# A change to a kernel

A Trainium2 kernel in Tile. Each change is traced through the code before it is run; then its result is given, and at the end why.

## The inputs

From the reference program:

~~~python
kernel_name = 'mk_conv_seq_d4_conv_nchw256_6ddeb5'
~~~

The reference program's inputs, by name, type and shape:

~~~text
x: float32 [16, 256, 28, 28]
L0_conv_weights: float32 [256, 256, 3, 3]
L0_conv_gamma: float32 [256]
L0_conv_beta: float32 [256]
L1_conv_a_move: float32 [256]
L1_conv_a_alpha1: float32 [256]
L1_conv_a_alpha2: float32 [256]
L1_conv_a_w: float32 [256, 256, 3, 3]
L1_conv_a_bn1: float32 [4, 256]
L1_conv_a_bn2: float32 [4, 256]
L1_conv_a_scale: float32 [256]
L1_conv_a_se_w1: float32 [32, 256]
L1_conv_a_se_b1: float32 [32]
L1_conv_a_se_w2: float32 [256, 32]
L1_conv_a_se_b2: float32 [256]
L1_conv_f_move: float32 [256]
L1_conv_f_alpha2: float32 [256]
L1_conv_f_w: float32 [256, 256]
L1_conv_f_bn1: float32 [4, 256]
L1_conv_f_bn2: float32 [4, 256]
L1_conv_f_scale: float32 [256]
L1_conv_f_se_w1: float32 [32, 256]
L1_conv_f_se_b1: float32 [32]
L1_conv_f_se_w2: float32 [256, 32]
L1_conv_f_se_b2: float32 [256]
L2_conv_w1: float32 [256, 256, 3, 3]
L2_conv_w2: float32 [256, 256, 3, 3]
L2_conv_g1: float32 [256]
L2_conv_b1: float32 [256]
L2_conv_g2: float32 [256]
L2_conv_b2: float32 [256]
L2_conv_g3: float32 [256]
L2_conv_b3: float32 [256]
L2_conv_a1: float32 [256]
L2_conv_a2: float32 [256]
L2_conv_a3: float32 [256]
L3_conv_Wq: float32 [64, 256]
L3_conv_Wk: float32 [64, 256]
L3_conv_Wv: float32 [64, 256]
L3_conv_Wp: float32 [256, 64]
~~~

## The kernel

This version passes the check below. Parts that the changes do not touch are left out, as marked.

~~~python
from contextlib import ExitStack
import concourse.bass as bass
import concourse.tile as tile
from concourse import mybir
from concourse.masks import make_identity
from concourse._compat import with_exitstack
F32 = mybir.dt.float32
FR = mybir.dt.float32r
BF16 = mybir.dt.bfloat16
I16 = mybir.dt.int16
I32 = mybir.dt.int32
AF = mybir.ActivationFunctionType
ALU = mybir.AluOpType
AX = mybir.AxisListType
ET = mybir.EngineType
PSUM = bass.MemoryType.PSUM
P = 128
B = 16
S = 28
N = S * S
HN = N // 2
HR = S // 2
K9 = 256 * 9
MC = 112
GN, GC = N // 4, MC // 4
NC_ = N // MC
EPS = 1e-5
PACK = 4095.0
SAFE = 3.2e6
ROUND = 1.5 * 2**23
LIMIT = 1e18
VECS = (
# ... lines 33 to 38 left out
def conv_seq_kernel(tc: tile.TileContext, d: dict, out: bass.AP):
    again = forward(tc, d, out, False)
    with tc.If(again > 0):
        forward(tc, d, out, True)
@with_exitstack
def forward(ctx: ExitStack, tc: tile.TileContext, d: dict, out: bass.AP, careful: bool):
    nc = tc.nc
    V, A, T = nc.vector, nc.scalar, nc.tensor
    const = ctx.enter_context(tc.tile_pool(name="const", bufs=1))
    wpool = ctx.enter_context(tc.tile_pool(name="wpool", bufs=1))
    small = ctx.enter_context(tc.tile_pool(name="small", bufs=3))
    xpool = ctx.enter_context(tc.tile_pool(name="xpool", bufs=1))
    dram = ctx.enter_context(tc.tile_pool(name="dram", bufs=1, space=bass.MemoryType.DRAM))
    vec = const.tile([P, len(VECS), 2], F32, name="vec")
    nc.gpsimd.dma_start(out=vec, in_=d["vecs"])
    def pv(name):
        return vec[:, VECS.index(name), :]
    ones = const.tile([P, 1], F32, name="ones")
    nc.gpsimd.memset(ones, 1.0)
    def float_pads(pool, tag):
        t = pool.tile([P, 2, 2, S + 2, S + 2], FR, tag=tag, name="fpads")
        for i in (0, S + 1):
            nc.gpsimd.memset(t[:, :, :, i:i + 1, :].bitcast(F32), 0.0)
            nc.gpsimd.memset(t[:, :, :, :, i:i + 1].bitcast(F32), 0.0)
        return t
    CHUNKS = [(k, g) for g in range(3) for k in range(2)]
    rounding, unrounding = (const.tile([P, 1], F32, name=n) for n in ("rounding", "unrounding"))
    for t, c in ((rounding, ROUND), (unrounding, -ROUND)):
        nc.gpsimd.memset(t, c)
    doubts = const.tile([P, 8 * B + 6], F32, name="doubts")
    nc.gpsimd.memset(doubts, 0.0)
    def vtile(name):
        return const.tile([P, 2], F32, name=name)
    def tt(o, a, b, op):
        V.tensor_tensor(o, a, b, op)
        return o
    def rsqrt(name, v, half=None):
        r, t = (const.tile(list(v.shape), F32, name=name + q) for q in ("_r", "_t"))
        A.activation(t, v, AF.Sqrt)
        V.reciprocal(r, t)
        tt(t, r, r, ALU.mult)
        if half is not None:
            tt(r, r, half, ALU.mult)
        else:
            V.tensor_scalar(r, r, -0.5, None, ALU.mult)
        tt(t, t, v, ALU.mult)
        V.scalar_tensor_tensor(r, t, -3.0, r, ALU.add, ALU.mult)
        return r
    class Moments:
        def __init__(self, name, early, late, early_count):
            self.parts = const.tile([P, 2, early, 6], F32, tag="parts", name=name + "_parts")
            self.fin = const.tile([P, 2, 3 + 6 * late], F32, name=name + "_fin")
            self.mv = const.tile([P, 2, 2], F32, name=name + "_mv")
            self.early, self.count, self.name = early, float(early_count), name
        def part(self, at, k):
            return self.parts[:, k, at, :] if at < self.early else self.fin[:, k, 6 * (at - self.early) + 3:][:, 0:6]
        def gather(self):
            nc.gpsimd.memset(self.fin[:, :, 0:1], self.count)
            for k in range(2):
                V.bn_aggr(self.fin[:, k, 1:3], self.parts[:, k].rearrange("p c s -> p (c s)"))
            V.tensor_scalar(self.fin[:, :, 2:3], self.fin[:, :, 2:3], self.count, None, ALU.mult)
        def doubt(self, out):
            n = 0
            for p in (self.parts[:, 0].rearrange("p c s -> p (c s)"), self.fin[:, 0, 3:]):
                p = p.rearrange("p (c s) -> p c s", s=3)
                q = out[:, n:n + p.shape[1]]
                n += p.shape[1]
                nc.gpsimd.tensor_tensor(q, p[:, :, 1], p[:, :, 1], ALU.mult)
                nc.gpsimd.tensor_tensor(q, q, p[:, :, 0], ALU.mult)
                nc.gpsimd.tensor_tensor(q, q, p[:, :, 2], ALU.add)
                nc.gpsimd.tensor_scalar(q, q, 1.0 / SAFE, None, ALU.mult)
        def __call__(self):
            for k in range(2):
                V.bn_aggr(self.mv[:, k, :], self.fin[:, k, :])
            return self.mv[:, :, 0], self.mv[:, :, 1]
    def norm(name, moments, gamma, beta, sf=None, then=lambda r: None):
        half, e = vtile(name + "_half"), vtile(name + "_e")
        V.tensor_scalar(half, gamma, -0.5, None, ALU.mult)
# ... lines 117 to 130 left out
    def load_taps(pool, src, k, g, tag="st", bufs=2):
        st = pool.tile([P, 3, 256], F32, tag=tag, name="st", bufs=bufs)
        nc.sync.dma_start(out=st, in_=src[k, :, 3 * g:3 * g + 3, :])
        return st
    def packed_weights(pool, **kw):
        return pool.tile([P, 6, 3, P], FR, name="wpk", **kw)
    class Step:
        def __init__(self, load, work):
            self.load, self.work = load, work
    def load_ahead(steps, n, now=True):
        for s in steps[:n] if now else ():
            s.load()
        return [lambda s=s, t=t: (s.work(), t.load() if t else None)[0] for s, t in zip(steps, steps[n:] + [None] * n)]
    def sign_weights(pool, dst, src, total, acc, stage=("st", 2), tmp=None, ab_tag="rn", sg=("sg", 1)):
        sts = {}
        tmp = tmp or pool
        def load(k, g):
            if (k, g) not in sts:
                sts[k, g] = load_taps(pool, src, k, g, *stage)
        def sign(k, g):
            st = sts[k, g]
            n = CHUNKS.index((k, g))
            t = tmp.tile([P, 3, 256], BF16, tag=sg[0], name="sg", bufs=sg[1])
            A.activation(t, st, AF.Sign, saturate=False)
            return lambda: V.scalar_tensor_tensor(
                dst[:, n], t[:, :, P:], PACK, t[:, :, 0:P], ALU.mult, ALU.add
            )
        def add_up(k, g):
            st = sts.pop((k, g))
            ab = tmp.tile([P, 256], F32, tag=ab_tag, name="ab", bufs=4 if ab_tag == "rn" else 2)
            V.tensor_reduce(ab, st.rearrange("p t o -> p o t"), AX.X, ALU.add, apply_absolute_value=True)
            return lambda: total_up(k, g, ab)
        def total_up(k, g, ab):
            part = acc.tile([P, 2], F32, tag="sm", name="sumabs")
            for mo in range(2):
                T.matmul(part[:, mo:mo + 1], lhsT=ab[:, mo * P:(mo + 1) * P], rhs=ones, start=True, stop=True)
            if k == 0 and g == 0:
                V.tensor_scalar(total, part, 1.0 / K9, None, ALU.mult)
            else:
                V.scalar_tensor_tensor(total, part, 1.0 / K9, total, ALU.mult, ALU.add)
        return [[Step(lambda c=c: load(*c), lambda c=c, f=f: f(*c)) for c in CHUNKS] for f in (sign, add_up)]
    def both(first, second):
        def work(f, s):
            rest = f.work(), s.work()
            return lambda: [r() for r in rest]
        return [Step(f.load, lambda f=f, s=s: work(f, s)) for f, s in zip(first, second)]
    def split2(dsts, st):
        V.tensor_scalar(st, st, -1.0, 1.0, ALU.max, ALU.min)
        A.copy(dsts[0], st)
        tt(dsts[1], st, dsts[0].bitcast(F32), ALU.subtract)
    def sign_layer(pads, w, temp, sign, post, steps, moments, together=1):
# ... lines 182 to 184 left out
        size = 6 // groups
        def products(*js):
            for j in js:
                pss[j] = conv_ps()
            for n, (k, g) in enumerate(CHUNKS):
                for j in js:
                    for t in range(3):
# ... lines 192 to 197 left out
                        )
        def apart(j):
            for g in range(groups):
                t, ab, ps = temp("t1"), temp(), pss[j][:, g, :HN]
                A.activation(t, ps, AF.Identity, bias=rounding, scale=1.0 / PACK)
                A.activation(ab[:, 1], t, AF.Identity, bias=unrounding)
                V.scalar_tensor_tensor(ab[:, 0], ab[:, 1], -PACK, ps, ALU.mult, ALU.add)
                if g == 0:
                    abs_[j] = ab
                else:
                    tt(abs_[j], abs_[j], ab, ALU.add)
        def sign_image(i):
            for r0, r1 in ((0, HR + 1), (HR + 1, S)) if i < together else ((0, S),):
                sign(i, slice(r0, r1), lambda k: inner(pads[:, i % 2], k, r0, r1))
# ... lines 212 to 231 left out
    def inner(pad, k, r0=0, r1=S):
        return pad[:, k, 1 + r0:1 + r1, 1:S + 1]
    def img(ap):
        return ap.rearrange("p (a b) -> p a b", b=S)
    def combine(name, a, f, c=0.0):
        v = vtile(name)
        V.tensor_scalar(v, a, f, c, ALU.mult, ALU.add)
        return v
    def halves_moments(name):
        return Moments(name, 2 * B - 3, 3, (2 * B - 3) * HN)
    sf0, sf1, sf2 = vtile("sf0"), vtile("sf1"), vtile("sf2")
    w0 = packed_weights(wpool, tag="wa")
    n0d = [dram.tile([P, 2, N], I16, name=f"n0d_{b}") for b in range(B)]
    x2d = [dram.tile([P, 2, N], F32, name=f"x2d_{b}") for b in range(B)]
    x2 = [None] * B
    def room_x2(b, pool=xpool, bufs=3):
        x2[b] = pool.tile([P, 2, N], F32, tag="x2", name=f"x2_{b}", bufs=bufs)
    def load_x2(b, *room):
        room_x2(b, *room)
        nc.sync.dma_start(out=x2[b], in_=x2d[b])
    with tc.tile_pool(name="ps_conv", bufs=3, space=PSUM) as psc, \
            tc.tile_pool(name="ps_sm", bufs=2, space=PSUM) as pss:
        def conv_ps():
            return psc.tile([P, 2, 512], F32, tag="cv", name="cv")
        idle = const.tile([P, 512], BF16, name="idle")
        def keep_busy(n):
            ps = pss.tile([P, 512], F32, tag="sm", name="unused")
            for _ in range(n):
                tc.keep_in_program_order(T.matmul(ps, lhsT=idle[:, 0:P], rhs=idle, start=True, stop=True))
        with tc.tile_pool(name="ph1", bufs=1) as ph:
            fpads = float_pads(ph, "vs")
            xs, ns = [None] * B, [None] * B
            def load_x(b, integers=False, rows=((0, S),)):
                if not xs[b]:
                    xs[b] = ph.tile([P, 2, N], F32, tag="xs", name=f"xs{b}", bufs=4)
                for r0, r1 in rows:
                    n = slice(r0 * S, r1 * S)
                    nc.sync.dma_start(out=xs[b][:, :, n], in_=d["x"][b][:, :, n])
                if integers:
                    ns[b] = ph.tile([P, 2, N], I16, tag="n", name=f"n{b}", bufs=2)
                    nc.sync.dma_start(out=ns[b], in_=n0d[b])
            def sign0(b, rows, out):
                for k in range(2):
                    A.activation(out(k), img(xs[b][:, k, :])[:, rows], AF.Sign, saturate=False)
                if rows.stop == S and b + 3 < B:
                    load_x(b + 3)
            def temp(tag=None):
                if tag:
                    return ph.tile([P, HN], F32, tag=tag, name=tag, bufs=2)
                return ph.tile([P, 2, HN], F32, tag="rn", name="ab", bufs=4)
            signs, sums_ = sign_weights(ph, w0, d["w0"], sf0, pss, ("yu", 6), sg=("t1", 2))
            top, bottom = ((0, HR + 1),), ((HR + 1, S),)
            load_x(0, rows=top)
            signs[0].load()
            load_x(0, rows=bottom)
            for step in signs[1:]:
                step.load()
            load_x(1, rows=top + bottom)
            load_x(2)
            A.activation(small.tile([P, 1], F32, tag="mv", name="root"), ones, AF.Sqrt)
            for step in signs:
                step.work()()
            nc.gpsimd.memset(idle, 0.0)
            pads = [const.tile([P, 2, S + 2, S + 2], BF16, tag=f"pad{i}", name=f"pad{i}") for i in range(2)]
            for p in pads:
                nc.gpsimd.memset(p, 0.0)
            w1 = [ph.tile([P, 2, 3, 4, 256], FR, name=f"w1_{i}") for i in range(2)]
            fw = [ph.tile([P, 2, 256], FR, name=f"fw_{i}") for i in range(2)]
            def w1_step(k, c):
                sts = []
                def load():
                    sts.append(xpool.tile([P, 3, 256], F32, tag="x2", name="st", bufs=3))
                    nc.sync.dma_start(out=sts[0], in_=d["w1"][k, :, c::3, :])
                def work():
                    st = sts[0]
                    V.tensor_scalar(st, st, -1.0, 1.0, ALU.max, ALU.min)
                    t = ph.tile([P, 3, 256], F32, tag="rn", name="asm", bufs=4)
                    a, s, m = (t[:, i, :] for i in range(3))
                    tt(a, st[:, 0, :], st[:, 2, :], ALU.add)
                    tt(s, a, st[:, 1, :], ALU.add)
                    tt(m, a, st[:, 1, :], ALU.subtract)
                    for u, (w, f) in enumerate(((st[:, 0, :], 1.0), (s, 0.5), (m, 0.5), (st[:, 2, :], -1.0))):
                        hi, lo = (x[:, k, c, u, :] for x in w1)
                        A.activation(hi, w, AF.Copy, scale=f)
                        V.scalar_tensor_tensor(lo, w, f, hi.bitcast(F32), ALU.mult, ALU.subtract)
                return Step(load, work)
            def fw_step():
                sts = []
                def load():
                    sts.append(xpool.tile([P, 3, 256], F32, tag="x2", name="stf", bufs=3))
                    nc.sync.dma_start(out=sts[0][:, 0:2, :], in_=d["fw"])
                return Step(load, lambda: split2(fw, sts[0][:, 0:2, :]))
            bns = [vec[:, VECS.index(f"{q}_bn1_0"):VECS.index(f"{q}_bn2_3") + 1, :] for q in "af"]
            s_bn, c_bn = (const.tile([P, 4, 2], F32, name=q) for q in ("s_bn", "c_bn"))
# ... lines 326 to 329 left out
            mix_x, mix_y, mix_c = (const.tile([P, 2, 2], F32, name=n) for n in ("mix_x", "mix_y", "mix_c"))
            w_1, w_2, b_1 = (ph.tile(sh, F32, name=n) for sh, n in (([P, 2, P], "se1"), ([P, 256], "se2"), ([64, 1], "seb")))
            for t in (w_1, w_2):
                nc.gpsimd.memset(t, 0.0)
            def constants():
# ... lines 335 to 337 left out
                v = const.tile([P, 4, 2], F32, name="v_bn")
# ... lines 339 to 368 left out
            def post0(j, ab):
                b, h = divmod(j, 2)
                if h == 0:
                    ns[b] = ph.tile([P, 2, N], I16, tag="n", name=f"n{b}", bufs=2)
                for mo in range(2):
                    V.bn_stats(mom.part(j, mo), ab[:, mo])
                A.copy(ns[b][:, :, h * HN:(h + 1) * HN], ab)
                if h == 1:
                    nc.gpsimd.dma_start(out=n0d[b], in_=ns[b])
# ... lines 378 to 383 left out
            hidden = [ph.tile([P, 2], F32, name=f"hidden{i}") for i in range(3)]
# ... lines 385 to 388 left out
            def hidden_sums(p):
                ps = pss.tile([P, 2], F32, tag="sm", name="hid")
                for k in range(2):
                    T.matmul(ps, lhsT=w_1[:, k, :], rhs=p[:, :, k], start=(k == 0), stop=(k == 1))
                return [ps[32 * g:32 * g + 32, g:g + 1] for g in range(2)]
            def gate_bias():
                for g, h in enumerate(hidden_sums(mix_c)):
                    rows = slice(32 * g, 32 * g + 32)
                    tt(b_1[rows], h, b_1[rows], ALU.add)
            vs = ph.tile([P, 2, 4, 2, HR, S + 2], FR, tag="vs", name="vs")
            sums = {}
            def sums_of(t):
                if t not in sums:
                    sums[t] = [small.tile([P, 2, 2], F32, tag=q, name=f"{q}{t}", bufs=4) for q in ("sx", "sy")]
                    for g in range(2):
                        if not 0 <= t - 1 - g < B:
                            for v in sums[t]:
                                nc.gpsimd.memset(v[:, g], 0.0)
                return sums[t]
            def full(tag, name, bufs):
                return ph.tile([P, N], F32, tag=tag, name=name, bufs=bufs)
            def relu_neg(ap, bias=0.0, scale=-1.0, apart=False):
                r = full("rn", "rn", 4)
                for i in range(2) if apart else (slice(0, 2),):
                    A.activation(
                        r if len(ap.shape) == 2 else halves(r)[:, i], ap if len(ap.shape) == 2 else ap[:, i], AF.Relu,
                        bias=bias, scale=scale,
                    )
                return r
            def enter(b, k, sc):
                x = xs[b][:, k, :]
                V.scalar_tensor_tensor(
                    x, ns[b][:, k, :], sc[:, k:k + 1], x, ALU.mult, ALU.add,
                    accum_out=sums_of(b + 1)[0][:, 0, k:k + 1],
                )
            def sign1(b, k):
                A.activation(
                    inner(pads[b % 2], k), img(xs[b][:, k, :]), AF.Sign, bias=zb1[:, k:k + 1], saturate=False
                )
            def transform(b, u, k=slice(0, 2)):
                rows = pads[b % 2].rearrange("p k (i two) c -> p k two i c", two=2)
                e, o = rows[:, :, 0], rows[:, :, 1]
                e0, e1, o0, o1 = e[:, :, 0:HR], e[:, :, 1:HR + 1], o[:, :, 0:HR], o[:, :, 1:HR + 1]
                x, y, op = (
                    (e0, e1, ALU.subtract), (o0, e1, ALU.add), (e1, o0, ALU.subtract), (o0, o1, ALU.subtract)
                )[u]
                tt(vs[:, b % 2, u, k], x[:, k], y[:, k], op)
            rx = {}
            def residual_a(b, k):
                rx[k] = relu_neg(xs[b][:, k, :], nbi0[:, k:k + 1])
            def residual_b(b, k):
                x = xs[b][:, k, :]
                V.scalar_tensor_tensor(x, rx.pop(k), ra1[:, k:k + 1], x, ALU.mult, ALU.add)
# ... lines 442 to 454 left out
            uvs = wpool.tile([P, 2, 2, HN], F32, tag="wa", name="uvs")
            ys, us = {}, {}
            pairs = {}
            def conv_pair(b, mo, i, u):
                if i == 0:
                    pairs[b, mo, u > 0 and u < 3] = conv_ps()
                conv(b, mo, u, pairs[b, mo, u > 0 and u < 3][:, i, :HN])
            def sum_pair_a(b, mo):
                t = temp("t1")
                A.activation(
                    t, pairs[b, mo, True][:, 0, :HN], AF.Identity, bias=c1[:, mo:mo + 1], scale=s1[:, mo:mo + 1]
                )
                pairs[b, mo] = t
            def sum_pair_b(b, mo):
                ps, t = pairs.pop((b, mo, True)), pairs.pop((b, mo))
                uv = uvs[:, mo]
                for i, s in enumerate((s1, ns1)):
                    V.scalar_tensor_tensor(uv[:, i], ps[:, 1, :HN], s[:, mo:mo + 1], t, ALU.mult, ALU.add)
                pairs[b, mo] = uv
            def rows_out(b, mo):
                ps, uv = pairs.pop((b, mo, False)), pairs.pop((b, mo))
                y = full("yu", f"y{b}_{mo}", 6)
                ys[b, mo] = y
                two = y.rearrange("p (a two b) -> p two a b", two=2, b=S)
                for i in range(2):
                    V.scalar_tensor_tensor(
                        two[:, i], ps[:, i, :HN].rearrange("p (a b) -> p a b", b=S), s1[:, mo:mo + 1],
                        uv[:, i].rearrange("p (a b) -> p a b", b=S), ALU.mult, ALU.add,
                    )
            def prelu_a(b, mo):
                pairs[b, mo] = relu_neg(ys[b, mo])
            def prelu_b(b, mo):
                y = ys[b, mo]
                V.scalar_tensor_tensor(
                    y, pairs.pop((b, mo)), ra2[:, mo:mo + 1], y, ALU.mult, ALU.add,
                    accum_out=sums_of(b + 1)[1][:, 0, mo:mo + 1],
                )
            def hidden_x(t):
                p = small.tile([P, 2, 2], F32, tag="g0", name="g0")
                return tt(p, sums_of(t)[0], mix_x, ALU.mult)
            def hidden_a(t, p):
                r = small.tile([P, 2, 2], F32, tag="g1", name="g1")
                tt(r, sums_of(t)[1], mix_y, ALU.mult)
                return hidden_sums(tt(p, p, r, ALU.add))
            def hidden_b(t, sums):
                h = hidden[t % 3]
                for g, ps in enumerate(sums):
                    rows = slice(32 * g, 32 * g + 32)
                    A.activation(h[rows, g:g + 1], ps, AF.Relu, bias=b_1[rows])
                return h
            def gates(h):
                ps = pss.tile([P, 2, 2], F32, tag="sm", name="gate")
                g = small.tile([P, 2, 2], F32, tag="gate", name="gates")
                for k in range(2):
                    T.matmul(ps[:, k], lhsT=w_2[:, k * P:(k + 1) * P], rhs=h, start=True, stop=True)
                A.activation(g.rearrange("p i k -> p k i"), ps, AF.Sigmoid)
                return tt(g, g, s_bn[:, 1::2], ALU.mult)
            z2 = [None] * B
            def branch1_a(b, k, g):
                A.activation(ys[b, k], ys[b, k], AF.Identity, bias=ones, scale=g[:, k:k + 1])
            def branch1_b(b, k):
                if k == 0:
                    room_x2(b)
                    z2[b] = ph.tile([P, 2, N], FR, tag="z2", name=f"z2_{b}", bufs=1)
                V.scalar_tensor_tensor(
                    x2[b][:, k, :], xs[b][:, k, :], bi0[:, k:k + 1], ys.pop((b, k)), ALU.add, ALU.mult,
                    accum_out=sums_of(b + 2)[0][:, 1, k:k + 1],
                )
            def branch1_c(b, k):
                A.activation(z2[b][:, k, :], x2[b][:, k, :], AF.Sign, bias=zb2[:, k:k + 1])
# ... lines 525 to 538 left out
            def unit_u(b, mo, u=None, vector=False):
                m, ps = slice(mo, mo + 1), us[b, mo][:, :, :HN]
                if u is None:
                    u = full("yu", f"u{b}_{mo}", 6)
                if vector:
                    for h in range(2):
                        V.tensor_scalar(halves(u)[:, h], ps[:, h], s3[:, m], c3[:, m], ALU.mult, ALU.add)
                else:
                    A.activation(halves(u), ps, AF.Identity, bias=c3[:, m], scale=s3[:, m])
                us[b, mo] = (u, ps)
            def unit_r(b, mo, apart=False):
                m = slice(mo, mo + 1)
                u, ps = us[b, mo]
                us[b, mo] = (u, relu_neg(ps, nc3[:, m], ns3[:, m], apart))
            def unit_b(b, mo):
                u, r = us[b, mo]
                V.scalar_tensor_tensor(
                    u, r, rf2[:, mo:mo + 1], u, ALU.mult, ALU.add, accum_out=sums_of(b + 2)[1][:, 1, mo:mo + 1]
                )
            def branch2(b, k, g):
                v = x2[b][:, k, :]
                V.scalar_tensor_tensor(
                    v, us.pop((b, k))[0], g[:, k:k + 1], v, ALU.mult, ALU.add, accum_out=sum_x2[:, k, b:b + 1]
                )
                if b == 0:
                    V.tensor_scalar(shift[:, k:k + 1], sum_x2[:, k, 0:1], -1.0 / N, None, ALU.mult)
                if k == 1:
                    nc.gpsimd.dma_start(out=x2d[b], in_=x2[b])
            def squares(x, bias, out):
                A.activation(full("rn", "square", 4), x, AF.Square, bias=bias, accum_out=out)
            def products(x, bias, y, out):
                V.scalar_tensor_tensor(full("rn", "product", 4), x, bias, y, ALU.add, ALU.mult, accum_out=out)
            def squares2(b, k):
                squares(x2[b][:, k, :], shift[:, k:k + 1], sum_sq[:, k, b:b + 1])
            sum_x2, sum_sq = (const.tile([P, 2, B], F32, name=q) for q in ("sum_x2", "sum_sq"))
# ... lines 574 to 663 left out
            sc0 = bi0 = zb1 = nbi0 = None
            def first(sc):
                enter(0, 0, sc)
            with tc.manual_schedule(engines={ET.PE, ET.DVE, ET.Activation}):
# ... lines 668 to 704 left out
                last = wpool.tile([P, 2, N], F32, tag="wa", name="last")
# ... lines 706 to 731 left out
                A.activation(small.tile([P, 1], F32, tag="mv", name="root"), ones, AF.Sqrt)
                def moments1():
                    tt(d1, su, g, ALU.mult)
                    tt(q1, sum_uu, g, ALU.mult)
                    tt(m1, m1, d1, ALU.add)
                    tt(q1, q1, sum_uv, ALU.add)
                    V.tensor_scalar(m1, m1, 1.0 / (B * N), None, ALU.mult)
                    tt(q1, q1, g, ALU.mult)
                    tt(d1, m1, shift, ALU.add)
                    tt(q1, q1, v1, ALU.add)
                    tt(d1, d1, d1, ALU.mult)
                    V.scalar_tensor_tensor(v1, q1, 1.0 / (B * N), d1, ALU.mult, ALU.subtract)
                    return m1, v1
# ... lines 745 to 747 left out
        ppool = ctx.enter_context(tc.tile_pool(name="ppool", bufs=1))
        pt = [ppool.tile([P, 2, N], F32, name=f"p_{b}") for b in range(B)]
        with tc.tile_pool(name="ph2", bufs=1) as ph:
            w2b = packed_weights(ph, tag="wb")
            fpads = float_pads(ph, "fpads")
            def temp(tag="ab"):
                shape = [P, 2, HN] if tag == "ab" else [P, HN]
                return ph.tile(shape, F32, tag=tag, name=tag, bufs=3 if tag == "ab" else 2)
            keep_busy(12)
            order = [B - 3, B - 2, B - 1] + list(range(B - 3))
            def sign2(x, scale, bias, rows, out):
                for k in range(2):
                    A.activation(
                        out(k), img(x[:, k, :])[:, rows], AF.Sign,
                        bias=bias[:, k:k + 1], scale=scale[:, k:k + 1], saturate=False,
                    )
            def load_p(i):
                b = order[i]
                x2[b] = pt[b]
                nc.sync.dma_start(out=x2[b], in_=x2d[b])
            def sign2a(i, rows, out):
                sign2(x2[order[i]], sg1, bg1, rows, out)
                if rows.stop == S and i + 5 < B:
                    load_p(i + 5)
            for i in (3, 4):
                load_p(i)
            def post2(order, alpha, mom, doubt):
                if careful:
                    beta = combine(mom.name + "_beta", alpha, -1.0, 1.0)
                def post(j, ab):
                    i, h = divmod(j, 2)
                    for mo in range(2):
                        y = ab[:, mo]
                        p = pt[order[i]][:, mo, h * HN:(h + 1) * HN]
                        if careful:
                            r = temp("t1")
                            A.activation(r, y, AF.Relu, scale=-1.0)
                            V.scalar_tensor_tensor(p, r, beta[:, mo:mo + 1], y, ALU.mult, ALU.add)
                        else:
                            V.scalar_tensor_tensor(p, y, alpha[:, mo:mo + 1], y, ALU.mult, ALU.max)
                        V.bn_stats(mom.part(j, mo), p)
                    if not careful:
# ... lines 790 to 792 left out
            def first_loads(some=steps[:2]):
                for s in some:
                    s.load()
            steps = [first_loads] + load_ahead(steps, 2, now=False)
            mom = halves_moments("l2b")
            sign_layer(fpads, w2a, temp, sign2a, post2(order, pv("a1"), mom, doubts[:, 4 * B:6 * B]), steps, mom)
            keep_busy(30)
            sg2, bg2 = norm("l2b", mom, pv("g2"), pv("b2"), sf1)
            mom = halves_moments("l2c")
            sign_layer(
                fpads, w2b, temp, lambda i, rows, out: sign2(pt[i], sg2, bg2, rows, out),
                post2(range(B), pv("a2"), mom, doubts[:, 6 * B:8 * B]), [], mom,
            )
            keep_busy(45)
            sg3, bg3 = norm("l2c", mom, pv("g3"), pv("b3"), sf2)
            tt(bg3, bg3, cc, ALU.add)
            A.activation(small.tile([P, 2], F32, tag="mv", name="e"), sg3, AF.Exp, scale=0.0)
    wqk = const.tile([P, 2, P], F32, name="wqk")
    wv = const.tile([P, 2, 64], F32, name="wv")
    wp = const.tile([P, 256], F32, name="wp")
    nc.sync.dma_start(out=wqk, in_=d["wqk"])
    nc.sync.dma_start(out=wv, in_=d["wv"])
    for i in range(2):
        nc.sync.dma_start(out=wp[64 * i:64 * i + 64, :], in_=d["wp"])
    if careful:
        finish_to(tc, sg3, bg3, pv("a3"), pt, load_x2, x2, xd := [
            dram.tile([P, 2, N], F32, name=f"xd_{b}") for b in range(B)
        ])
        va = [const.tile([MC, NC_, P], F32, tag=f"pad{i}", name=f"va{i}") for i in range(2)]
        for i in range(2):
            nc.gpsimd.memset(va[i][:, :, 64:P], 1.0)
        attend_shifted(tc, d, out, wqk, wv, wp, va, xd)
        return None
    worst = const.tile([P, 4 * B], F32, name="worst")
    nc.gpsimd.memset(worst, 0.0)
    sure = const.tile([P, 1], F32, name="sure")
    finish = (sg3, bg3, pt, x2d, x2, load_x2, idle)
    keys = [wpool.tile([P, NC_, 4, 32], F32, tag=t, name=f"keys{t}") for t in ("wa", "wa2")]
    attend_unshifted(tc, d, out, wqk, wv, wp, keys, worst, pv, finish)
    w1_, ok, flag = (small.tile([P, 1], t, name=n) for t, n in ((F32, "w1_"), (F32, "ok"), (I32, "flag")))
    V.tensor_reduce(sure, doubts, AX.X, ALU.max)
    V.tensor_scalar(sure, sure, 1.0, None, ALU.is_le)
    V.tensor_reduce(w1_, worst, AX.X, ALU.add)
    V.scalar_tensor_tensor(ok, w1_, LIMIT, sure, ALU.is_le, ALU.mult)
    with tc.tile_pool(name="ps_ok", bufs=1, space=PSUM) as pool:
        count = pool.tile([P, 1], F32, name="count")
        T.matmul(count[0:1, :], lhsT=ok, rhs=ones, start=True, stop=True)
        V.tensor_scalar(flag[0:1, :], count[0:1, :], -1.0, float(P), ALU.mult, ALU.add)
    return nc.values_load(flag[0:1, 0:1], min_val=0, max_val=P)
@with_exitstack
def finish_to(ctx, tc, sg3, bg3, alpha, x, load_x2, x2, xd):
    nc = tc.nc
    V, A = nc.vector, nc.scalar
    ph = ctx.enter_context(tc.tile_pool(name="ph3", bufs=2))
    beta = ph.tile([P, 2], F32, name="na3")
    V.tensor_scalar(beta, alpha, -1.0, 1.0, ALU.mult, ALU.add)
    for b in range(B):
        load_x2(b)
        for k in range(2):
            v, r = x[b][:, k, :], ph.tile([P, N], F32, tag="r", name="r")
            A.activation(v, v, AF.Identity, bias=bg3[:, k:k + 1], scale=sg3[:, k:k + 1])
            V.tensor_tensor(v, v, x2[b][:, k, :], ALU.add)
            A.activation(r, v, AF.Relu, scale=-1.0)
            V.scalar_tensor_tensor(v, r, beta[:, k:k + 1], v, ALU.mult, ALU.add)
        nc.sync.dma_start(out=xd[b], in_=x[b])
def two_banks(pool, tag):
    return pool.tile([P, 2, 512], F32, tag=tag, name=tag)
def halves(ap):
    return ap.rearrange("p (h n) -> p h n", h=2)
def project_v(nc, pool, v_, x, wv):
    ps = two_banks(pool, "mi")
    for c in range(NC_):
        for k in range(2):
            nc.tensor.matmul(
                ps[:MC, 0, c * 64:(c + 1) * 64], lhsT=x[:, k, c * MC:(c + 1) * MC], rhs=wv[:, k, :],
                start=(k == 0), stop=(k == 1),
            )
    nc.scalar.copy(v_[:, :, 0:64], ps[:MC, 0, :NC_ * 64].rearrange("p (c r) -> p c r", r=64))
@with_exitstack
def attend_unshifted(ctx, tc, d, out, wqk, wv, wp, keys, worst, pv, finish):
    nc = tc.nc
    V, A, T = nc.vector, nc.scalar, nc.tensor
    sg3, bg3, x, x2d, x2, load_x2, idle = finish
    ph = ctx.enter_context(tc.tile_pool(name="ph3", bufs=1))
    pssc = ctx.enter_context(tc.tile_pool(name="ps_sc", bufs=2, space=PSUM))
    psav = ctx.enter_context(tc.tile_pool(name="ps_av", bufs=1, space=PSUM))
    psmi = ctx.enter_context(tc.tile_pool(name="ps_mi", bufs=1, space=PSUM))
    pssm = ctx.enter_context(tc.tile_pool(name="ps_sm", bufs=1, space=PSUM))
    ones, turned = (ph.tile([P, 2, 32], F32, name=n) for n in ("ones64", "turned"))
    nc.gpsimd.memset(turned, 0.0)
    nc.gpsimd.memset(turned[:, :, 0:GC], 1.0)
    V.transpose(ones.rearrange("p a i -> p (a i)"), turned.rearrange("p a i -> p (a i)"))
    va = [ph.tile([P, NC_, 64], F32, name=f"v{i}") for i in range(2)]
    vt = ph.tile([P, NC_, 2, 32], F32, name="vt")
    for t in keys + [vt]:
        nc.gpsimd.memset(t, 0.0)
    alpha = pv("a3")
    def buf(name, bufs, dt=F32, shape=(P, 2, HN)):
        return ph.tile(list(shape), dt, tag=name, name=name, bufs=bufs)
    def one_bank(pool, tag):
        return pool.tile([P, 512], F32, tag=tag, name=tag)
    def finish_a(b, n=slice(0, N), ks=range(2)):
        for k in ks:
            v = x[b][:, k, n]
            A.activation(v, v, AF.Identity, bias=bg3[:, k:k + 1], scale=sg3[:, k:k + 1])
        if b >= 2 and 1 in ks:
            nc.gpsimd.dma_start(out=x[b], in_=x2d[b], accum_op=ALU.add)
    def finish_b(b, n=slice(0, N), ks=range(2)):
        for k in ks:
            v = x[b][:, k, n]
            if b < 2:
                V.tensor_tensor(v, v, x2[b][:, k, n], ALU.add)
            V.scalar_tensor_tensor(v, v, alpha[:, k:k + 1], v, ALU.mult, ALU.max)
    def keep_busy(n):
        ps = one_bank(pssm, "sm")
        for _ in range(n):
            T.matmul(ps, lhsT=idle[:, 0:P], rhs=idle, start=True, stop=True)
    qs = [None] * B
    def queries_keys(b, h, ps):
        for k in range(2):
            T.matmul(
                ps[:, h, :HN], lhsT=wqk[:, k, :], rhs=x[b][:, k, h * HN:(h + 1) * HN], start=(k == 0), stop=(k == 1)
            )
    def queries(b, h, ps):
        if h == 0:
            qs[b] = buf("q", 2, shape=(P, HN))
        A.copy(qs[b][64 * h:64 * h + 64], ps[0:64, h, :HN])
    def keys_to(b, rows, h, ps):
        copy = A.copy if rows else V.tensor_copy
        copy(
            keys[b % 2][64 * rows:64 * rows + 64, :, 2 * h:2 * h + 2, 0:GC].rearrange("p c g i -> p g c i"),
            ps[64:P, h, :HN].rearrange("p (g c i) -> p g c i", g=2, i=GC),
        )
    es, sums = {}, {}
    def scores(b, c):
        ps = two_banks(pssc, "sc")
        chunk = keys[b % 2].rearrange("p c g i -> p c (g i)")[:, c, :]
        for h in range(2):
            rows = slice(64 * h, 64 * h + 64)
            T.matmul(
                ps[:, h, :HN], lhsT=chunk[rows], rhs=qs[b][rows], start=True, stop=True
            )
        e = es[b, c] = buf("es", 7)
        A.activation(e, ps[:, :, :HN], AF.Exp, scale=0.125)
    def sum_up(b, *cs):
        for c in cs:
            late, e = c > 3, es[b, c]
            if c in (1, 5):
                sums[b, late] = buf(f"sum{c}", 2)
                (V if late else nc.gpsimd).tensor_tensor(sums[b, late], es[b, c - 1], e, ALU.add)
            elif c in (2, 3, 6):
                (V if late else nc.gpsimd).tensor_tensor(sums[b, late], sums[b, late], e, ALU.add)
    def sum_all(b):
        V.tensor_tensor(sums[b, True], sums[b, False], sums[b, True], ALU.add)
    def side_by_side(ps, w, e, start, stop):
        for h in range(2):
            T.matmul(ps[64 * h:64 * h + 64, :HN], lhsT=w, rhs=e[:, h, :], start=start, stop=stop)
    avs = [None] * B
    def values(b, c):
        if c == 0:
            avs[b] = one_bank(psav, "av")
        side_by_side(avs[b], va[b % 2][:, c, :], es[b, c], c == 0, c == NC_ - 1)
    os, dns = [None] * B, [None] * B
    def take_values(b, n=slice(0, HN)):
        if n.start == 0:
            os[b] = (buf("o", 2, shape=(P, HN)), buf("r", 2, shape=(P, HN)))
        A.copy(os[b][0][:, n], avs[b][:, n])
    def denominators(b):
        dns[b] = two_banks(pssc, "sc")[:, 0, :] if b == B - 1 else one_bank(pssm, "sm")
        parts = [sums[b, False], sums[b, True], es[b, NC_ - 1]] if b >= B - 2 else [sums[b, True]]
        for i, e in enumerate(parts):
            side_by_side(dns[b], ones.rearrange("p a i -> p (a i)"), e, i == 0, i == len(parts) - 1)
    def invert(b, n=slice(0, HN)):
        V.reciprocal(os[b][1][:, n], dns[b][:, n])
    def normalize(b, n=slice(0, HN)):
        o, r = os[b]
        V.tensor_tensor(o[:, n], o[:, n], r[:, n], ALU.mult)
    def watch(b, n=slice(0, HN)):
        for j, t in enumerate((dns[b], os[b][1])):
            i = 4 * b + 2 * (n.start > 0) + j
            A.activation(buf("junk", 1, shape=(P, HN))[:, n], t[:, n], AF.Copy, accum_out=worst[:, i:i + 1])
    def project_v(b):
        ps = one_bank(pssm, "sm")
        for a in range(2):
            for k in range(2):
                for g in range(4):
                    T.matmul(
                        ps[32 * g:32 * g + 32, a * GN:(a + 1) * GN], lhsT=wv[:, k, 32 * a:32 * a + 32],
                        rhs=x[b][:, k, g * GN:(g + 1) * GN], start=(k == 0), stop=(k == 1),
                    )
# ... lines 983 to 985 left out
        )
    def turn_v(b):
        V.transpose(va[b % 2].rearrange("p c r -> p (c r)"), vt.rearrange("p c a i -> p (c a i)"))
    def project(b, mo, ps=None, n=slice(0, HN)):
        ps = ps or two_banks(psmi, "mi")
        for h in range(2):
            rows = slice(64 * h, 64 * h + 64)
            T.matmul(
                ps[:, h, n], lhsT=wp[rows, mo * P:(mo + 1) * P], rhs=os[b][0][rows, n], start=True, stop=True
            )
        v = halves(x[b][:, mo, :])[:, :, n]
        V.tensor_tensor(v, ps[:, :, n], v, ALU.add)
    def store(b, mo=slice(0, 2)):
        nc.sync.dma_start(out=out[b][:, mo], in_=x[b][:, mo])
    for b in range(2):
        load_x2(b)
    with tc.manual_schedule(engines={ET.PE, ET.Activation, ET.DVE, ET.Pool}):
        ps = [two_banks(psmi, "mi"), two_banks(pssc, "sc")]
        for h in range(2):
            n = slice(h * HN, h * HN + HN)
            finish_a(0, n)
            finish_b(0, n)
# ... lines 1008 to 1016 left out
        finish_b(1, ks=(0,))
        turn_v(0)
        finish_b(1, ks=(1,))
        for b in range(B - 1):
            scores(b, 1)
            if b > 0:
                take_values(b - 1)
            if b == 0:
                finish_a(2)
            if b > 1:
                project(b - 2, 0)
            sum_up(b, 1)
            scores(b, 2)
            if b > 0:
                sum_up(b - 1, 6)
            scores(b, 3)
            sum_up(b, 2, 3)
            ps = two_banks(psmi, "mi")
            for h in range(2):
                queries_keys(b + 1, h, ps)
# ... lines 1037 to 1059 left out
            scores(b, 6)
            scores(b + 1, 0)
            if b > 1:
                project(b - 2, 1)
                store(b - 2)
            if b > 0:
                watch(b - 1)
            for c in range(4, NC_):
                values(b, c)
        b = B - 1
        scores(b, 1)
        take_values(b - 1)
        project(b - 2, 0)
        sum_up(b, 1)
        scores(b, 2)
        denominators(b - 1)
# ... lines 1076 to 1080 left out
        scores(b, 5)
        sum_up(b, 5)
        scores(b, 6)
        project(b - 2, 1)
        store(b - 2)
        watch(b - 1)
        for c in range(3):
            values(b, c)
        denominators(b)
        for c in range(3, NC_):
            values(b, c)
        take_values(b)
        parts = [slice(0, HN // 2), slice(HN // 2, HN)]
        for n in parts:
            invert(b, n)
        for n in parts:
            normalize(b, n)
        watch(b)
        project(b - 1, 0)
        sc = two_banks(pssc, "sc")
        project(b - 1, 1, sc)
        store(b - 1)
        for mo, ps in enumerate((two_banks(psmi, "mi"), two_banks(pssc, "sc"))):
            for n in parts:
                project(b, mo, ps, n)
            store(b, slice(mo, mo + 1))
@with_exitstack
def attend_shifted(ctx, tc, d, out, wqk, wv, wp, va, xd):
    nc = tc.nc
    V, A, T = nc.vector, nc.scalar, nc.tensor
    ph = ctx.enter_context(tc.tile_pool(name="ph4", bufs=1))
    pssc = ctx.enter_context(tc.tile_pool(name="ps_sc", bufs=2, space=PSUM))
    psav = ctx.enter_context(tc.tile_pool(name="ps_av", bufs=1, space=PSUM))
    psmi = ctx.enter_context(tc.tile_pool(name="ps_mi", bufs=1, space=PSUM))
    ident = ph.tile([P, P], F32, name="ident")
    make_identity(nc, ident)
    qk = [ph.tile([65, 2, N], F32, name=f"qk{i}") for i in range(2)]
# ... lines 1118 to 1121 left out
    def load(b):
        x2[b] = ph.tile([P, 2, N], F32, tag="x", name=f"x_{b}", bufs=4)
        nc.sync.dma_start(out=x2[b], in_=xd[b])
    def qkv(b):
        q, k_, v_ = qa[b % 2], ka[b % 2], va[b % 2]
        ps = two_banks(psmi, "mi")
        for k in range(2):
            for h in range(2):
                T.matmul(
                    ps[:, h, :HN], lhsT=wqk[:, k, :], rhs=x2[b][:, k, h * HN:(h + 1) * HN],
                    start=(k == 0), stop=(k == 1),
                )
        A.copy(halves(q[0:64, :]), ps[0:64, :, :HN])
        V.tensor_copy(halves(k_[0:64, :]), ps[64:P, :, :HN])
        project_v(nc, psmi, v_, x2[b], wv)
    def row_max(b):
        q, k_ = qa[b % 2], ka[b % 2]
        nm = ph.tile([MC, NC_], F32, tag="nm", name="nm", bufs=2)
        for c in range(NC_):
            ps = two_banks(pssc, "sc")
            for h in range(2):
                T.matmul(
                    ps[:MC, h, :HN], lhsT=q[0:64, c * MC:(c + 1) * MC], rhs=k_[0:64, h * HN:(h + 1) * HN],
                    start=True, stop=True,
                )
            V.tensor_reduce(nm[:, c:c + 1], ps[:MC, :, :HN], AX.XY, ALU.max, negate=True)
        return nm
    def put_max(b, nm):
        q = qa[b % 2]
        ps = two_banks(psav, "av")
        for c in range(NC_):
            T.matmul(
                ps[64:65, c // 4, (c % 4) * MC:(c % 4 + 1) * MC], lhsT=nm[:, c:c + 1], rhs=ident[:MC, :MC],
                start=True, stop=True,
            )
        A.copy(q[64:65, 0:4 * MC], ps[64:65, 0, 0:4 * MC])
        V.tensor_copy(q[64:65, 4 * MC:N], ps[64:65, 1, 0:3 * MC])
    def attend(b):
        q, k_, v_ = qa[b % 2], ka[b % 2], va[b % 2]
        av = two_banks(psav, "av")
        es = [None] * NC_
        def scores(c):
            ps = two_banks(pssc, "sc")
            for h in range(2):
                T.matmul(
                    ps[:MC, h, :HN], lhsT=k_[:, c * MC:(c + 1) * MC], rhs=q[:, h * HN:(h + 1) * HN],
                    start=True, stop=True,
                )
            es[c] = ph.tile([MC, 2, HN], F32, tag="es", name="es", bufs=3)
            A.activation(es[c], ps[:MC, :, :HN], AF.Exp, scale=0.125)
# ... lines 1172 to 1179 left out
        r = ph.tile([64, 2, HN], F32, tag="r", name="r", bufs=1)
        o = ph.tile([64, 2, HN], F32, tag="o", name="o", bufs=1)
        V.reciprocal(r, av[64:P, :, :HN])
        V.tensor_tensor(o, av[0:64, :, :HN], r, ALU.mult)
        return o
    def project(b, o):
        for mo in range(2):
            ps = two_banks(psmi, "mi")
            for h in range(2):
                T.matmul(
                    ps[:, h, :HN], lhsT=wp[0:64, mo * P:(mo + 1) * P], rhs=o[:, h, :], start=True, stop=True
                )
            x = halves(x2[b][:, mo, :])
            V.tensor_tensor(x, ps[:, :, :HN], x, ALU.add)
        nc.sync.dma_start(out=out[b], in_=x2[b])
# ... lines 1195 to 1209 left out
def kernel(**inputs):
# ... lines 1211 to 1213 left out
    def get(name):
        return np.asarray(inputs[name])
    def taps(w):
        return w.reshape(256, 2, P, 9).transpose(1, 2, 3, 0)
    def rows(w):
        return w.reshape(w.shape[0], 2, P).transpose(2, 1, 0)
# ... lines 1220 to 1233 left out
        "w1": taps(get(L1 + "a_w")),
# ... lines 1235 to 1248 left out
    for name, a in arrays.items():
        a = np.ascontiguousarray(a)
        feed[f"in_{name}_dram"] = a
        d[name] = nc.dram_tensor(f"in_{name}_dram", a.shape, mybir.dt.from_np(a.dtype), kind="ExternalInput").ap()
    out = nc.dram_tensor("out_0_dram", (B, P, 2, N), F32, kind="ExternalOutput").ap()
# ... lines 1254 to 1259 left out
~~~

## The check

Each version is built for the chip and then run in the instruction-level simulator with its race detector on. The run must end, and the outputs must be finite and agree with the reference within bounds. A version can fail by a data race, a semaphore race, a deadlock, NaN or inf, wrong values, a read of memory that it has not written, or a refusal by the build. The simulator fills memory that was never written with NaN and refuses most reads of bytes that still belong to an earlier tile. Tile gives a tile its slot at its first write; tiles of one tag take their slots in the order in which the code first writes them, while other ready work may be reordered; a deadlock over slots is found when the kernel is built.

## Change 1, to the kernel above

~~~diff
--- before.py
+++ after.py
@@ -281,8 +281,8 @@
                 return ph.tile([P, 2, HN], F32, tag="rn", name="ab", bufs=4)
             signs, sums_ = sign_weights(ph, w0, d["w0"], sf0, pss, ("yu", 6), sg=("t1", 2))
             top, bottom = ((0, HR + 1),), ((HR + 1, S),)
+            signs[0].load()
             load_x(0, rows=top)
-            signs[0].load()
             load_x(0, rows=bottom)
             for step in signs[1:]:
                 step.load()
@@ -825,19 +825,10 @@
         return None
     worst = const.tile([P, 4 * B], F32, name="worst")
     nc.gpsimd.memset(worst, 0.0)
-    sure = const.tile([P, 1], F32, name="sure")
+    flag = const.tile([P, 1], I32, name="flag")
     finish = (sg3, bg3, pt, x2d, x2, load_x2, idle)
     keys = [wpool.tile([P, NC_, 4, 32], F32, tag=t, name=f"keys{t}") for t in ("wa", "wa2")]
-    attend_unshifted(tc, d, out, wqk, wv, wp, keys, worst, pv, finish)
-    w1_, ok, flag = (small.tile([P, 1], t, name=n) for t, n in ((F32, "w1_"), (F32, "ok"), (I32, "flag")))
-    V.tensor_reduce(sure, doubts, AX.X, ALU.max)
-    V.tensor_scalar(sure, sure, 1.0, None, ALU.is_le)
-    V.tensor_reduce(w1_, worst, AX.X, ALU.add)
-    V.scalar_tensor_tensor(ok, w1_, LIMIT, sure, ALU.is_le, ALU.mult)
-    with tc.tile_pool(name="ps_ok", bufs=1, space=PSUM) as pool:
-        count = pool.tile([P, 1], F32, name="count")
-        T.matmul(count[0:1, :], lhsT=ok, rhs=ones, start=True, stop=True)
-        V.tensor_scalar(flag[0:1, :], count[0:1, :], -1.0, float(P), ALU.mult, ALU.add)
+    attend_unshifted(tc, d, out, wqk, wv, wp, keys, worst, doubts, flag, pv, finish)
     return nc.values_load(flag[0:1, 0:1], min_val=0, max_val=P)
 @with_exitstack
 def finish_to(ctx, tc, sg3, bg3, alpha, x, load_x2, x2, xd):
@@ -869,7 +860,7 @@
             )
     nc.scalar.copy(v_[:, :, 0:64], ps[:MC, 0, :NC_ * 64].rearrange("p (c r) -> p c r", r=64))
 @with_exitstack
-def attend_unshifted(ctx, tc, d, out, wqk, wv, wp, keys, worst, pv, finish):
+def attend_unshifted(ctx, tc, d, out, wqk, wv, wp, keys, worst, doubts, flag, pv, finish):
     nc = tc.nc
     V, A, T = nc.vector, nc.scalar, nc.tensor
     sg3, bg3, x, x2d, x2, load_x2, idle = finish
@@ -881,7 +872,6 @@
     ones, turned = (ph.tile([P, 2, 32], F32, name=n) for n in ("ones64", "turned"))
     nc.gpsimd.memset(turned, 0.0)
     nc.gpsimd.memset(turned[:, :, 0:GC], 1.0)
-    V.transpose(ones.rearrange("p a i -> p (a i)"), turned.rearrange("p a i -> p (a i)"))
     va = [ph.tile([P, NC_, 64], F32, name=f"v{i}") for i in range(2)]
     vt = ph.tile([P, NC_, 2, 32], F32, name="vt")
     for t in keys + [vt]:
@@ -987,14 +977,24 @@
     def turn_v(b):
         V.transpose(va[b % 2].rearrange("p c r -> p (c r)"), vt.rearrange("p c a i -> p (c a i)"))
     def project(b, mo, ps=None, n=slice(0, HN)):
-        ps = ps or two_banks(psmi, "mi")
+        ps = two_banks(psmi, "mi") if ps is None else ps
+        size = n.stop - n.start
         for h in range(2):
             rows = slice(64 * h, 64 * h + 64)
             T.matmul(
-                ps[:, h, n], lhsT=wp[rows, mo * P:(mo + 1) * P], rhs=os[b][0][rows, n], start=True, stop=True
+                ps[:, h, :size], lhsT=wp[rows, mo * P:(mo + 1) * P], rhs=os[b][0][rows, n], start=True, stop=True
             )
         v = halves(x[b][:, mo, :])[:, :, n]
-        V.tensor_tensor(v, ps[:, :, n], v, ALU.add)
+        return lambda: V.tensor_tensor(v, ps[:, :, :size], v, ALU.add)
+    w1, ok, sure = (ph.tile([P, 1], F32, name=n) for n in ("w1", "ok", "sure"))
+    def doubts_so_far():
+        V.tensor_reduce(sure, doubts, AX.X, ALU.max)
+        V.tensor_scalar(sure, sure, 1.0, None, ALU.is_le)
+    def raise_flag(ps):
+        V.tensor_reduce(w1, worst, AX.X, ALU.add)
+        V.scalar_tensor_tensor(ok, w1, LIMIT, sure, ALU.is_le, ALU.mult)
+        T.matmul(ps[0:1, 0:1], lhsT=ok, rhs=turned[:, 0, 0:1], start=True, stop=True)
+        return lambda: V.tensor_scalar(flag[0:1, :], ps[0:1, 0:1], -1.0, float(P), ALU.mult, ALU.add)
     def store(b, mo=slice(0, 2)):
         nc.sync.dma_start(out=out[b][:, mo], in_=x[b][:, mo])
     for b in range(2):
@@ -1017,6 +1017,7 @@
         finish_b(1, ks=(0,))
         turn_v(0)
         finish_b(1, ks=(1,))
+        V.transpose(ones.rearrange("p a i -> p (a i)"), turned.rearrange("p a i -> p (a i)"))
         for b in range(B - 1):
             scores(b, 1)
             if b > 0:
@@ -1024,7 +1025,7 @@
             if b == 0:
                 finish_a(2)
             if b > 1:
-                project(b - 2, 0)
+                project(b - 2, 0)()
             sum_up(b, 1)
             scores(b, 2)
             if b > 0:
@@ -1060,7 +1061,7 @@
             scores(b, 6)
             scores(b + 1, 0)
             if b > 1:
-                project(b - 2, 1)
+                project(b - 2, 1)()
                 store(b - 2)
             if b > 0:
                 watch(b - 1)
@@ -1069,7 +1070,7 @@
         b = B - 1
         scores(b, 1)
         take_values(b - 1)
-        project(b - 2, 0)
+        project(b - 2, 0)()
         sum_up(b, 1)
         scores(b, 2)
         denominators(b - 1)
@@ -1081,8 +1082,12 @@
         scores(b, 5)
         sum_up(b, 5)
         scores(b, 6)
-        project(b - 2, 1)
+        project(b - 2, 1)()
         store(b - 2)
+        doubts_so_far()
+        for mo in range(2):
+            project(b - 1, mo, two_banks(pssc, "sc"))()
+        store(b - 1)
         watch(b - 1)
         for c in range(3):
             values(b, c)
@@ -1096,14 +1101,19 @@
         for n in parts:
             normalize(b, n)
         watch(b)
-        project(b - 1, 0)
-        sc = two_banks(pssc, "sc")
-        project(b - 1, 1, sc)
-        store(b - 1)
-        for mo, ps in enumerate((two_banks(psmi, "mi"), two_banks(pssc, "sc"))):
-            for n in parts:
-                project(b, mo, ps, n)
-            store(b, slice(mo, mo + 1))
+        banks = [two_banks(psmi, "mi")[:, 0, :], two_banks(pssc, "sc")[:, 0, :], one_bank(pssm, "sm"), one_bank(psav, "av")]
+        adds = [
+            project(b, mo, banks[2 * i + mo][:, :HN].rearrange("p (h n) -> p h n", h=2), n)
+            for i, n in enumerate(parts) for mo in range(2)
+        ]
+        for add in adds[0::2]:
+            add()
+        store(b, slice(0, 1))
+        up = raise_flag(two_banks(pssc, "sc")[:, 0, :])
+        for add in adds[1::2]:
+            add()
+        store(b, slice(1, 2))
+        up()
 @with_exitstack
 def attend_shifted(ctx, tc, d, out, wqk, wv, wp, va, xd):
     nc = tc.nc
~~~

### Trace

1. The hunks, in order.
- H1: `signs[0].load()` moves ahead of `load_x(0, rows=top)`; sync-queue DMAs into tag "yu" and `xs[0]`.
- H2: `sure`, `w1_`, `ok` and pool `ps_ok` leave `forward`; `flag` becomes a `const` I32 tile; `doubts` and `flag` are passed on.
- H3: signature of `attend_unshifted`.
- H4 and H6: the `V.transpose` from `turned` into `ones` moves into the manual schedule, after `finish_b(1, ks=(1,))`.
- H5: `project` writes `ps[:, h, :size]` and returns the add as a lambda; new `w1`, `ok`, `sure`, `doubts_so_far`, `raise_flag`.
- H7 to H9: `project(b - 2, ·)()`.
- H10: `doubts_so_far()`, the two projections of image 14 in tag "sc", and `store(14)` move before `watch(14)`.
- H11: the projections of image 15 use four single banks (tags "mi", "sc", "sm", "av"); adds deferred; flag raised.

2. H1. The two DMAs write different tiles, and the order of first writes within "yu" and within "xs" is unchanged. Only the issue order moves.

3. H2, H3. `flag[0:1, :]` is written by `up()` before `nc.values_load(flag[0:1, 0:1])`; `const` stays open until `forward` returns. The arguments match the signature by position. With `ps_ok` go its allocation and the wait for a freed bank; PSUM stays at 4 ("sc") + 1 ("av") + 2 ("mi") + 1 ("sm") = 8 banks.

4. H4, H6. Is `ones` read before it is written? Its printed reader is `denominators`, reached first inside the `for b` loop, after the transpose. Lines 1008 to 1016 are left out. The transpose has one SBUF input, and its DVE neighbours are `finish_b` and later loop work, with SBUF inputs from partition 0. `turned[:, 0, 0:1]` is 1.0 on all 128 partitions, since `GC` = 112 // 4 = 28 and `memset(turned[:, :, 0:GC], 1.0)` covers column 0. So the count in `raise_flag` equals the old one taken against `ones`.

5. H7 to H9. With `n = slice(0, HN)`, `size` = 392, so `ps[:, h, :392]` is the old access. h = 0 goes to bank 0 and h = 1 to bank 1 of `two_banks`. Trips b = 2, 8 and 14 project images 0, 6 and 12, each add called at once. These hunks compute what they did before.

6. H10. `project(14, mo)` reads `os[14][0]`, which has to be normalized first. `denominators(b - 1)` stands before lines 1076 to 1080, which are left out; no printed tail line normalizes image 14 and nothing here is assumed about them. Slots of "sc" (bufs 2): `scores(15, 5)` and `scores(15, 6)` are freed by their Exp; the two projection tiles follow, each freed by its own add, which comes next on DVE; `denominators(15)` then takes the slot of mo = 0. No cycle arises. The two row halves still write separate banks. `doubts` is memset in `forward` and completed before attention, so `sure` reads written bytes.

7. H11, shapes. `parts` = [0:196], [196:392]; `size` = 196. Each `banks[j]` is one 512-column bank; `[:, :HN].rearrange("p (h n) -> p h n", h=2)` gives [128, 2, 196]. So h = 0 is columns 0 to 195 (bytes 0 to 783) and h = 1 is columns 196 to 391 (bytes 784 to 1567) of the same 2 KiB bank. Mapping: adds[0] = (part 0, mo 0, "mi"), adds[1] = (part 0, mo 1, "sc"), adds[2] = (part 1, mo 0, "sm"), adds[3] = (part 1, mo 1, "av"). `adds[0::2]` completes mo 0 before `store(b, slice(0, 1))`, `adds[1::2]` completes mo 1 before the second store. The indexing is right.

8. H11, accumulation flags. Both matmuls in a bank carry `start=True, stop=True`. The second clears the written-bits over the bank but leaves the data of the first, and nothing accumulates later. Values survive that.

9. H11, row tiles. Do the two matmuls of one `project` call collide? For h = 0: `lhsT=wp[0:64, ...]`, `rhs=os[15][0][0:64, n]`; for h = 1: `wp[64:128, ...]`, `os[15][0][64:128, n]`. K = 64 with operands starting at partitions 0 and 64. The Trainium skill, "TensorE: Matmul & The Clock Gate", states that the row of the tile position comes from the start partition of the operands and that matmuls on distinct row groups run concurrently, a few nanoseconds apart. These two are therefore different row tiles. Each has M = 128 and writes all four quadrants of its output.

10. In the passing code the two wrote `ps[:, 0, n]` and `ps[:, 1, n]` of a `[P, 2, 512]` tile, two banks. After the change both land in one bank on all 128 partitions. The Trainium skill, "PSUM — Partial Sum Buffer", states that different row tiles may not access one bank at once, that software has to synchronise them, and that such a pair raises the collision error at four or more fp32 columns per matmul; here there are 196. Disjoint columns do not avoid a bank collision.

11. Does any wait separate them? They are issued back to back on TensorE: `for h in range(2): T.matmul(...)`. They write disjoint columns of one tile, so there is no data dependency, and Tile gives two TensorE instructions queue order only, which does not suffice across row tiles. Both inputs of h = 1 come from the same `normalize(b, n)` instruction as those of h = 0, so its wait is met at the same moment. Starting and finishing in program order does not stop the overlap. The conflict stands, first in bank 0 of the "mi" tile for (part 0, mo 0), then in each of the three other banks.

12. H11, slots. "mi" was freed by the add of `project(13, 1)`. banks[1] takes the "sc" slot of `project(14, 1)`. "sm" is freed after `watch(14)`, "av" after `take_values(15)`. `raise_flag` needs the other "sc" slot, held by `dns[15]`, freed after `invert` and `watch(15)`, both earlier in their queues. On DVE the reduce of `worst` waits only on `watch(15)` on ScalarE. The flag matmul does not wait on adds[1]. No deadlock shows.

13. Operand legality. Each add has one PSUM input and one SBUF input. `raise_flag` uses K = 128, M = 1, N = 1 in fp32, and `up()` reads PSUM and writes I32 to SBUF. `ps is None` avoids a truth test on an access pattern. `worst` is memset and fully updated before its reduce.

14. Weighing. Steps 2 to 8, 12 and 13 close. Steps 9 to 11 leave four pairs of unordered TensorE writes from row tiles 0 and 64 into one bank, present on every schedule and on the unconditional first pass. The builder might refuse such a pair, but nothing printed shows that check. The forecast is a PSUM bank conflict reported as a race at the first projection of image 15.

Verdict before the run: it fails with a data race (chance of passing: 14 in 100).

### Result

The version failed with a data race.

~~~text
PsumBankConflict: PSUM bank conflict (core 0): PE WRITE(mi_8971) and the earlier PE WRITE(mi_8971) both use PSUM bank 5, partitions 0-31, and nothing orders them: the earlier instruction is PE instruction #4857 and engine PE is only synchronized with PE instructions through #4856. PSUM collision: two Tensor Engine matmuls from different row tiles (stationary operands at SBUF partitions 0 and 64, tiling mode 64x128) write the same PSUM bank quadrant (partitions 0-127 and 0-127) without ordering. The PE array runs different row tiles of one tiling mode concurrently; on trn2 this is NRT error 1004 (PSUM_COLLISION) at 4 or more fp32 columns per matmul and silently wrong sums at 1-2 columns.
Prior Instruction I-8975 :  PE Matmult wait:S[DVE_49]>=1289 out=[dt.float32@mi_8971_set:[[1024, 128], [1, 196]]] in=[dt.float32@o_8960_set:[[392, 64], [1, 196]], dt.float32@wp_7069_set:[[256, 64], [1, 128]]] start_tensor_calc=True stop_tensor_calc=True tile_size=(64, 128) tile_position=(0, 0) 
Current Instruction I-8976 :  PE Matmult out=[dt.float32@mi_8971_set+196:[[1024, 128], [1, 196]]] in=[dt.float32@o_8960_set+25088:[[392, 64], [1, 196]], dt.float32@wp_7069_set+16384:[[256, 64], [1, 128]]] start_tensor_calc=True stop_tensor_calc=True tile_size=(64, 128) tile_position=(64, 0)  update:S[PE_49]+=2
~~~

## Trying a fix

Steps 9 to 11 found this fault. I-8975 (tile_position (0, 0)) and I-8976 (tile_position (64, 0)) are the h = 0 and h = 1 matmuls into `mi_8971`, offsets 0 and 196, both in bank 5. Each h needs its own bank; two two-bank tiles supply that.

~~~diff
--- before.py
+++ after.py
@@ -1102,8 +1102,8 @@
             normalize(b, n)
         watch(b)
-        banks = [two_banks(psmi, "mi")[:, 0, :], two_banks(pssc, "sc")[:, 0, :], one_bank(pssm, "sm"), one_bank(psav, "av")]
+        banks = [two_banks(psmi, "mi"), two_banks(pssc, "sc")]
         adds = [
-            project(b, mo, banks[2 * i + mo][:, :HN].rearrange("p (h n) -> p h n", h=2), n)
-            for i, n in enumerate(parts) for mo in range(2)
+            project(b, mo, banks[mo][:, :, n], n)
+            for n in parts for mo in range(2)
         ]
         for add in adds[0::2]:
~~~

Every bank now receives one row tile only: h = 0 in the first bank and h = 1 in the second, with the parts at columns 0 to 195 and 196 to 391. Queue order suffices there. The second part's `start=True` clears written-bits but not data, as `project_v` already relies on. Slots stay free, since "mi" and "sc" had their old tiles released. The remaining risk is a fault in the flag or its reads that the first one hid. Chance of passing: 88 in 100.

The patched version passed the check.

The run confirms that the conflict is gone and that no second fault lay behind it in the simulator; the patched version was not run on a chip. The patch cures the fault and keeps the deferred adds and the early flag matmul. It gives up the four separate tiles: both parts of one `mo` share two banks, so the add of the first part also waits for the second part's matmuls. "sm" and "av" go unused there.

## Why change 1 failed

The rule comes from the Trainium skill, "PSUM — Partial Sum Buffer": different row tiles may not access one bank at once, and software must order them. Before the change, `ps[:, h, n]` of a `[P, 2, 512]` tile protected the same loop, with one bank per `h`.

A chip would be harmed too: that page and the message both give error 1004 at four or more fp32 columns, and these matmuls write 196 (not run on a chip).

The trace in hindsight. One sentence of step 11 is false: of the inputs of h = 1 only `os[15][0]` comes from `normalize(b, n)`, while `wp` is loaded by DMAs in `forward`, one per row half. Earlier projections had already read both halves of `wp`, so no wait falls between the two matmuls and the conclusion holds. Steps 9 to 11 decided it, on the columns of step 7. The message settles the doubt of step 14: the build did not refuse the pair. The three other pairs were not reached, since the run stopped at the first; the patched version removes them too. Steps 4 and 6 rested on left-out lines. The patched version keeps the moved transpose and the early projections of image 14, so in the simulator those doubts close. It no longer takes "sm" and "av" for the projections of image 15.

To carry over. When a change packs matmul outputs into fewer PSUM banks, check the start partition of each matmul's operands. Matmuls from different row tiles of one tiling mode that write the same quadrants need separate banks, a wait or an explicit drain, even at disjoint columns.
